# A change to a kernel

A Trainium2 kernel in raw Bass. Each change is traced through the code before it is run; then its result is given, and at the end why.

## The inputs

From the reference program:

~~~python
kernel_name = 'mk_early_fusion_d1_tok_img1024_r4_daef81'
~~~

The reference program's inputs, by name, type and shape:

~~~text
x: float32 [8, 1, 256, 256]
txt: float32 [8, 77, 256]
L0_attn_log_neg_real: float32 [64]
L0_attn_imag: float32 [64]
L0_attn_B_mat: float32 [64, 256]
L0_attn_C_mat: float32 [256, 64]
L0_attn_D: float32 [256]
L0_attn_gamma: float32 [256]
L0_attn_beta: float32 [256]
L0_ffn_gate_w: float32 [8, 256]
L0_ffn_gate_b: float32 [8]
L0_ffn_w1: float32 [8, 256, 1024]
L0_ffn_b1: float32 [8, 1024]
L0_ffn_w2: float32 [8, 1024, 256]
L0_ffn_b2: float32 [8, 256]
~~~

## The kernel

This version passes the check below. Parts that the changes do not touch are left out, as marked.

~~~python
from contextlib import ExitStack
import concourse.bass as bass
from concourse import mybir
F32, F16, BF16 = mybir.dt.float32, mybir.dt.float16, mybir.dt.bfloat16
I32, U32 = mybir.dt.int32, mybir.dt.uint32
ALU, ACT, AX = mybir.AluOpType, mybir.ActivationFunctionType, mybir.AxisListType
P = 128
BATCH, IMG, TXT, D = 8, 256, 77, 256
L = IMG + TXT
NTOK = BATCH * L
NTXT = BATCH * TXT
IMG_TILES = BATCH * IMG // P
TXT_TILES = -(-NTXT // P)
TXT_LAST = NTXT - (TXT_TILES - 1) * P
NT = IMG_TILES + TXT_TILES
STATE = 64
E, HID, TOPK = 8, 1024, 2
KD, KH = D // P, HID // P
SLOT_TILES = (TOPK * NTOK + E * (P - 1)) // P
ROWS = NTOK + P
MID = NTOK // 2
XW = D + E
EPS = 1e-5
TWO_PI = 6.283185307179586
PI_A = 6.28125
PI_B = 0.0019350051879882812
PI_C = TWO_PI - PI_A - PI_B
ROUND = 12582912.0
X_SCALE = 2.0 ** 9
TINY = 2.0 ** -60
BST_RING = 8
UNROLL = 20
PEEL = 2
LOOPS = (SLOT_TILES - PEEL - 4) // UNROLL
REST = range(PEEL + LOOPS * UNROLL, SLOT_TILES)
X_RING = 5
PACK = 8
def build(nc, t, out):
    with ExitStack() as ctx:
        def sb(name, shape, dt=F32):
            return ctx.enter_context(nc.sbuf_tensor(name, shape, dt))
        def sem(name):
            return ctx.enter_context(nc.semaphore(name))
# ... lines 44 to 53 left out
        ARENA = 18216
# ... lines 55 to 74 left out
        def w_buf(e):
            return e % 2 if e < E - 1 else 0
        def w_turn(e):
            return e // 2 + 1 if e < E - 1 else E // 2 + 1
        def w1_stage(e):
            return w1_buf[w_buf(e)]
        def w2_stage(e):
            return w2_buf[w_buf(e)]
# ... lines 83 to 113 left out
        pick = [take(NT, E) for _ in range(2)]
        slot_f, tile_f = take(TOPK, NT), take(TOPK, NT)
        picked = take(E, NT, dt=BF16, bytes_each=2)
        assert cursor[0] <= tables_end
        cursor[0] = 0
        onehot_slot = take(2 * NT, P, dt=F16, bytes_each=2)
        onehot_tile = take(2 * NT, SLOT_TILES, dt=F16, bytes_each=2)
        cursor[0] = 0
        h_act = [take(HID) for _ in range(2)]
# ... lines 123 to 131 left out
        iota_slot = sb("iota_slot", [P, P], F16)
        iota_tile = sb("iota_tile", [P, SLOT_TILES])
        token_val = sb("token_val", [P, NT])
        valid = sb("valid", [P, NT])
        prefix_w = sb("prefix_w", [P, P], BF16)
# ... lines 137 to 146 left out
        tr = [sb(f"tr{i}", [P, NT]) for i in range(3)]
        within_f = sb("within_f", [P, TOPK, NT], F16)
        ssm = sb("ssm", [P, 40])
        wmax = sb("wmax", [P, E, 3])
# ... lines 151 to 156 left out
        bank = [ctx.enter_context(nc.psum_tensor(f"bank{i}", [P, 512], F32)) for i in range(8)]
# ... lines 158 to 162 left out
        xn_dram = nc.dram_tensor("xn_rows", [ROWS, XW], F32, kind="Internal").ap()
# ... lines 164 to 168 left out
        v_step = sem("v_step")
# ... lines 170 to 187 left out
        y_psum, y_read = sem("y_psum"), sem("y_read")
        beta_done, txt_beta = sem("beta_done"), sem("txt_beta")
        angle_done, factors_done = sem("angle_done"), sem("factors_done")
        decay_done = sem("decay_done")
# ... lines 192 to 203 left out
        picked_done, rank_psum = sem("picked_done"), sem("rank_psum")
        onehots_done, onehot_pool, slot_psum = sem("onehots_done"), sem("onehot_pool"), sem("slot_psum")
        slots_done = sem("slots_done")
        b2_in = sem("b2_in")
        held = sem("held")
        x_idx, y_idx = sem("x_idx"), sem("y_idx")
        tile_onehot = sem("tile_onehot")
        x_here = [sem(f"x_here{i}") for i in range(X_RING)]
        x_turned = sem("x_turned")
# ... lines 213 to 218 left out
        TXTG = "text"
        PARTS = {"t0": (0, 2), "t1": (2, 4), "t2": (4, 5)}
        BACKS = {b + 1: [b] for b in range(BATCH)}
        for part, (k0, k1) in PARTS.items():
            BACKS[-(-min(k1 * P, NTXT) // TXT)].append(part)
        BACK = [g for step in sorted(BACKS) for g in BACKS[step]]
        FRONT = [TXTG] + list(range(BATCH))
        def group(g):
            if g == TXTG:
                return TXT_TILES, IMG_TILES, h_txt, u_txt
            if g in PARTS:
                k0, k1 = PARTS[g]
                return k1 - k0, IMG_TILES + k0, h_txt[:, k0:k1, :], u_txt[:, k0:k1, :]
            return 2, 2 * g, h[g % 3], u[g % 3]
        def f_no(g):
            return 1 if g in PARTS else FRONT.index(g) + 1
        def b_no(g):
            return BACK.index(g) + 1
        def segments(g):
            k0, k1 = PARTS[g]
            for k in range(k0, k1):
                for b in range(BATCH):
                    lo, hi_ = max(k * P, b * TXT), min((k + 1) * P, (b + 1) * TXT)
                    if lo < hi_:
                        yield k, lo - k * P, hi_ - k * P, b * L + IMG + lo - b * TXT
        N_SEG = sum(len(list(segments(g))) for g in PARTS)
        def wait_rows_out(eng):
            for i in range(3):
                eng.wait_ge(h1_out[i], 16 * len(range(i, BATCH, 3)))
                eng.wait_ge(xn_out[i], 16 * len(range(i, BATCH, 3)))
            eng.wait_ge(rest_out, 16 * (2 + 2 * N_SEG))
        def over_slots(x):
            return x.rearrange("p (a j) -> p a j", a=1).broadcast_to([P, NT, SLOT_TILES])
        def per_token(x):
            return x.rearrange("p (t a) -> p t a", a=1).broadcast_to([P, NT, SLOT_TILES])
        block = ctx.enter_context(nc.Block())
        @block.sync
        def _(sp):
            sp.dma_start(small[:, 0:16], t["cols"]).then_inc(cols_in, 16)
            def load_x(b):
                if b >= 1:
                    sp.wait_ge(diffs_done, b)
                sp.dma_start(x_top, t["x"][b, 0:IMG, :].rearrange("(k p) w -> p k w", p=P)).then_inc(x_in, 16)
                sp.dma_start(x_below, t["x"][b, 1:IMG + 1, :].rearrange("(k p) w -> p k w", p=P)).then_inc(x_in, 16)
            def frees(e):
                return e - 1 if e < E - 1 else e
            def load_w1(e):
                if e >= 2:
                    sp.wait_ge(lo1_done, frees(e))
                sp.dma_start(w1_stage(e), t["w1"][e].rearrange("(k p) h -> p k h", p=P)).then_inc(w1_in[w_buf(e)], 16)
            def load_w2(e):
                if e >= 2:
                    sp.wait_ge(lo2_done, frees(e))
                sp.dma_start(w2_stage(e), t["w2"][e].rearrange("(k p) o -> p k o", p=P)).then_inc(w2_in[w_buf(e)], 16)
# ... lines 273 to 284 left out
            sp.dma_start(xn_dram[NTOK:ROWS, :], zeros).then_inc(rest_out, 16)
            for name, dst in (("gateb_row", gateb_row), ("iota_slot", iota_slot[:, :]), ("iota_tile", iota_tile[:, :]),
                              ("token_val", token_val[:, :]), ("valid", valid[:, :]), ("prefix_w", prefix_w[:, :]),
                              ("ones_w", ones_w[:, :]), ("desc", desc[:, :]), ("pad_row", pad_row[:, :]),
                              ("ones_f", ones_f[:, :])):
                sp.dma_start(dst, t[name]).then_inc(consts2_in, 16)
            def store(g, dst, src, txt_src, ready, signal):
                sp.wait_ge(ready, b_no(g))
                if g in PARTS:
                    for k, p0, p1, row in segments(g):
                        sp.dma_start(dst[row:row + p1 - p0, 0:D], txt_src[p0:p1, k, :]).then_inc(rest_out, 16)
                else:
                    sp.dma_start(dst[L * g:L * g + IMG, 0:D].rearrange("(k p) d -> p k d", p=P),
                                 src(g)).then_inc(signal[g % len(signal)], 16)
            for step in range(BATCH + 2):
                if step + 2 < BATCH:
                    load_x(step + 2)
                for g in BACKS.get(step - 1, []):
                    store(g, xn_dram, lambda b: u[b % 3], u_txt, xn_done, xn_out)
                nxt = step + 2 if step + 2 < E - 1 else E - 1 if step == E - 2 else None
                if nxt is not None:
                    load_w1(nxt)
                    load_w2(nxt)
                for g in BACKS.get(step, []):
                    store(g, out, lambda b: h[b % 3], h_txt, h1_done, h1_out)
            sp.wait_ge(gates_done, 1)
# ... lines 311 to 317 left out
        def _(pool):
            G = nc.gpsimd
            n = [0]
            def link(ins):
                n[0] += 1
                ins.then_inc(p_step, 1)
                pool.wait_ge(p_step, n[0])
            def per_column(x, k):
                return x.rearrange("p (a d) -> p a d", a=1).broadcast_to([P, k, D])
            G.memset(h_txt[96:P, TXT_TILES - 1, :], 0.0).then_inc(txt_zeroed, 1)
            pool.wait_ge(txt_zeroed, 1)
            G.memset(zeros, 0.0).then_inc(zeroed, 1)
            pool.wait_ge(zeroed, 1)
            link(G.memset(turned_txt[:, NTXT:], 0.0))
            link(G.memset(mhalf[:, :], -0.5))
            def rstd_of(g, which, no):
                k, t0, _, _ = group(g)
                pool.wait_ge(stats_done[which], no)
                link(G.tensor_scalar(vpe[:, which, t0:t0 + k], mv[:, which, t0:t0 + k, 1], EPS, None, ALU.add))
                ins = G.tensor_tensor(rstd[:, which, t0:t0 + k], vpe[:, which, t0:t0 + k], mhalf[:, 0:k], ALU.pow)
                if which == 1 or g == TXTG:
                    ins.then_inc(rstd_done[which], 1)
                    return
                link(ins)
                link(G.tensor_scalar(vpe[:, which, t0:t0 + k], mv[:, which, t0:t0 + k, 0], -1.0, None, ALU.mult))
                G.tensor_tensor(shift[:, which // 2, t0:t0 + k], vpe[:, which, t0:t0 + k], rstd[:, which, t0:t0 + k],
                                ALU.mult).then_inc(rstd_done[which], 1)
            def diffs(b):
                pool.wait_ge(x_in, 32 * (b + 1))
                if b >= 1:
                    pool.wait_ge(sum_done, b)
                G.tensor_tensor(corner[:, 0, :, :], x_top[:, :, 0:D], x_below[:, :, 1:D + 1], ALU.subtract)
                G.tensor_tensor(corner[:, 1, :, :], x_below[:, :, 0:D], x_top[:, :, 1:D + 1],
                                ALU.subtract).then_inc(diffs_done, 1)
            def sums(b):
                pool.wait_ge(abs_done, b + 1)
                if b >= 3:
                    pool.wait_ge(h1_out[b % 3], 16 * (b // 3))
                    pool.wait_ge(xn_done, b_no(b - 3))
                G.tensor_tensor(h[b % 3], corner[:, 0, :, :], corner[:, 1, :, :], ALU.add).then_inc(sum_done, 1)
            def add_beta(g):
                k, _, hg, _ = group(g)
                pool.wait_ge(u_done, f_no(g))
                G.tensor_tensor(hg, hg, per_column(beta_row, k), ALU.add
                                ).then_inc(txt_beta if g == TXTG else beta_done, 1)
            def turn(b):
                pool.wait_ge(state_done, b + 1)
                if b >= 1:
                    pool.wait_ge(y_psum, b_no(b - 1))
                link(G.tensor_tensor(turned, state[:, 0:IMG], out_table[:, 0:IMG], ALU.mult))
                G.tensor_tensor(turned_txt[:, TXT * b:TXT * (b + 1)], state[:, IMG:L], out_table[:, IMG:L],
                                ALU.mult).then_inc(turned_done, 1)
            def factors():
                def col(i):
                    return ssm[:, i:i + 1]
                def op(dst, x, y, alu):
                    link(G.tensor_tensor(dst, x, y, alu))
                q, r, cos_1, sin_1 = col(0), col(1), col(5), col(4)
                theta, top, bottom = small[:, 1:2], small[:, 2:3], small[:, 3:4]
                re, im, den, cr, ci, tmp = (col(i) for i in (10, 11, 12, 13, 14, 15))
                pool.wait_ge(angle_done, 1)
                op(re, cos_1, r, ALU.mult)
                link(G.tensor_scalar(re, re, -1.0, None, ALU.add))
                op(im, sin_1, r, ALU.mult)
                op(den, q, q, ALU.mult)
                op(tmp, theta, theta, ALU.mult)
                op(den, den, tmp, ALU.add)
                op(den, den, mhalf[:, 0:1], ALU.pow)
                op(den, den, den, ALU.mult)
                op(cr, im, theta, ALU.mult)
                op(tmp, re, q, ALU.mult)
                op(cr, cr, tmp, ALU.subtract)
                op(cr, cr, den, ALU.mult)
                op(ci, im, q, ALU.mult)
                op(tmp, re, theta, ALU.mult)
                op(ci, ci, tmp, ALU.add)
                op(ci, ci, den, ALU.mult)
                link(G.tensor_scalar(ci, ci, -1.0, None, ALU.mult))
                op(col(16), ci, bottom, ALU.mult)
                op(tmp, cr, top, ALU.mult)
                op(col(16), col(16), tmp, ALU.add)
                op(col(17), ci, top, ALU.mult)
                op(tmp, cr, bottom, ALU.mult)
                G.tensor_tensor(col(17), col(17), tmp, ALU.subtract).then_inc(factors_done, 1)
            def largest(e):
                pool.wait_ge(squares_done, 2 * (e + 1))
                if e == 0:
                    pool.wait_ge(b1_max, 1)
                G.partition_all_reduce(wmax_all[:, e, :], wmax[:, e, :], P,
                                       bass.bass_isa.ReduceOp.max).then_inc(max_all, 1)
            diffs(0)
            sums(0)
            rstd_of(TXTG, 0, 1)
            diffs(1)
            rstd_of(0, 0, 2)
            factors()
            link(G.memset(decay, 1.0))
            G.tensor_scalar(decay, decay, ssm[:, 1:2], None, ALU.mult).then_inc(decay_done, 1)
            pool.wait_ge(consts_in, 16 * N_CONST)
            flat_diag = diag.rearrange("p k c -> p (k c)")
            link(G.tensor_scalar(flat_diag, flat_diag, 1.0, None, ALU.add))
            G.tensor_tensor(diag, diag, ident[:, :].rearrange("p (a c) -> p a c", a=1).broadcast_to([P, KD, P]),
                            ALU.mult).then_inc(diag_done, 1)
            sums(1)
            add_beta(TXTG)
            largest(0)
            for step in range(BATCH + 1):
                front, backs = step < BATCH, BACKS.get(step, [])
                if front:
                    add_beta(step)
                for g in backs:
                    rstd_of(g, 1, b_no(g))
                if 0 < step and step + 1 < BATCH:
                    sums(step + 1)
                if front:
                    turn(step)
                for g in backs:
                    rstd_of(g, 2, b_no(g))
                if step + 1 < BATCH:
                    rstd_of(step + 1, 0, f_no(step + 1))
                if step + 1 < E - 1:
                    largest(step + 1)
                if step == E - 1:
                    largest(E - 1)
                if step + 2 < BATCH:
                    diffs(step + 2)
            pool.wait_ge(consts2_in, 16 * N_CONST2)
            pool.wait_ge(tile_onehot, 1)
            k2 = slice(NT, 2 * NT)
            G.tensor_tensor(onehot_tile[:, k2, :], onehot_tile[:, k2, :], per_token(token_val[:, :]),
                            ALU.mult).then_inc(onehot_pool, 1)
            def hold():
                pool.sem_inc(held, 1)
            def gather_x(j, r):
                G.tensor_copy(token_index[:, r:r + 1], slot_token[:, bass.ds(j, 1)]).then_inc(x_idx, 1)
                pool.wait_ge(x_idx, j + 1)
                hold()
                G.indirect_dma_start(x_slot[r], None, xn_dram,
                                     bass.IndirectOffsetOnAxis(ap=token_index[:, r:r + 1], axis=0)
                                     ).then_inc(x_here[r], 16)
            def scatter(j, s, first=False):
                column = token_index[:, X_RING + s:X_RING + s + 1]
                G.tensor_copy(column, slot_token[:, bass.ds(j, 1)]).then_inc(y_idx, 1)
                pool.wait_ge(y_idx, j + 1)
                hold()
                pool.wait_ge(y_done, j + 1)
                hold()
                if not first:
                    pool.wait_ge(y_out, j * 16)
                    hold()
                G.indirect_dma_start(out, bass.IndirectOffsetOnAxis(ap=column, axis=0),
                                     y_gated[s], None, compute_op=ALU.add).then_inc(y_out, 16)
            def pool_step(j, s, r, first=False, x=True):
                if x:
                    gather_x(j + X_RING - 1, (r + X_RING - 1) % X_RING)
                scatter(j, s, first)
            pool.wait_ge(slots_done, 1)
            wait_rows_out(pool)
            pool.wait_ge(gates_out, 16 * (BATCH + N_SEG))
            for j in range(X_RING - 1):
                gather_x(j, j)
            for j in range(PEEL):
                pool_step(j, j, j, first=j == 0)
            with pool.Fori(0, LOOPS) as i:
                for k in range(UNROLL):
                    pool_step(i * UNROLL + (PEEL + k), k % 2, (PEEL + k) % X_RING)
            for j in REST:
                pool_step(j, j % 2, j % X_RING, x=j + X_RING - 1 < SLOT_TILES)
            pool.wait_ge(y_out, 16 * SLOT_TILES)
        @block.scalar
        def _(act):
            A = nc.scalar
            n = [0]
            def link(ins):
                n[0] += 1
                ins.then_inc(a_step, 1)
                act.wait_ge(a_step, n[0])
# ... lines 495 to 502 left out
            def absolute(b):
                act.wait_ge(diffs_done, b + 1)
                A.activation(corner, corner, ACT.Abs).then_inc(abs_done, 1)
            def copy_ut_txt():
                for i in range(KD * 2):
                    kd, part = i // 2, i % 2
                    lo, hi_ = (0, 4) if part == 0 else (4, 5)
                    act.wait_ge(ut_txt, i + 1)
                    A.activation(u_t_txt[:, kd, lo:hi_, :], ps_ut[:, 0:(hi_ - lo) * P].rearrange(
                        "p (a c) -> p a c", c=P), ACT.Copy).then_inc(ut_txt_done, 1)
            def copy_ut(b):
                act.wait_ge(ut_psum, f_no(b))
                if b >= 1:
                    act.wait_ge(y_psum, b_no(b - 1))
                A.activation(u_t, ps_ut[:, :].rearrange("p (k a c) -> p k a c", k=KD, a=2),
                             ACT.Copy).then_inc(ut_done, 1)
            def normalise1(b):
                _, t0, hb, ub = group(b)
                act.wait_ge(rstd_done[0], f_no(b))
                if b >= 3:
                    act.wait_ge(xn_out[b % 3], 16 * (b // 3))
                    act.wait_ge(xnt_psum, b_no(b - 3))
                for a in range(2):
                    ins = A.activation(ub[:, a, :], hb[:, a, :], ACT.Identity, bias=shift[:, 0, t0 + a:t0 + a + 1],
                                       scale=rstd[:, 0, t0 + a:t0 + a + 1])
                ins.then_inc(u_done, 1)
            def normalise3(g):
                k, t0, hg, ug = group(g)
                act.wait_ge(rstd_done[2], b_no(g))
                for a in range(k):
                    ins = A.activation(ug[:, a, :], hg[:, a, :], ACT.Identity, bias=shift[:, 1, t0 + a:t0 + a + 1],
                                       scale=rstd[:, 2, t0 + a:t0 + a + 1])
                ins.then_inc(xn_done, 1)
            def copy_xnt(g):
                k = group(g)[0]
                i = b_no(g)
                act.wait_ge(xnt_psum, i)
                if i > 1:
                    act.wait_ge(logits_done, i - 1)
                src = ps_xnt[:, :].rearrange("p (k a c) -> p k a c", k=KD, a=2)
                A.activation(xn_t[:, :, 0:k, :], src[:, :, 0:k, :], ACT.Copy).then_inc(xnt_done, 1)
            def square_sums(e, which):
                if which == 0:
                    act.wait_ge(w1_in[w_buf(e)], 16 * w_turn(e))
                    A.activation(w1_parts[:, e, 0], w1_stage(e), ACT.Square,
                                 accum_out=wmax[:, e, 0:1]).then_inc(squares_done, 1)
                else:
                    act.wait_ge(w2_in[w_buf(e)], 16 * w_turn(e))
                    A.activation(w2_parts[:, e, :, 0, :], w2_stage(e), ACT.Square,
                                 accum_out=wmax[:, e, 1:2]).then_inc(squares_done, 1)
            def high1(e):
                act.wait_ge(scale_done, e + 1)
                A.activation(w1_parts[:, e, 0], w1_stage(e), ACT.Copy, scale=wsc[:, e, 0:1]).then_inc(hi1_done, 1)
            def high2(e):
                A.activation(w2_parts[:, e, :, 0, :], w2_stage(e), ACT.Copy, scale=wsc[:, e, 1:2]).then_inc(hi2_done, 1)
# ... lines 558 to 563 left out
            for step in range(BATCH + 2):
                e = step if step < E - 1 else E - 1 if step == BATCH else None
                sq = step + 1 if step + 1 < E - 1 else E - 1 if step == E - 1 else None
                if step == 0:
                    copy_ut(0)
# ... lines 569 to 573 left out
                if step == BATCH:
                    for g in BACKS[step - 1]:
                        normalise3(g)
                        copy_xnt(g)
                if e is not None:
                    high1(e)
                if step > BATCH:
                    for g in BACKS[BATCH]:
                        normalise3(g)
                    copy_xnt(BACKS[BATCH][0])
                    high2(E - 1)
                    for g in BACKS[BATCH][1:]:
                        copy_xnt(g)
                if 0 < step < BATCH:
                    copy_ut(step)
                if step < BATCH:
                    for g in BACKS.get(step - 1, []):
                        normalise3(g)
                if 0 < step and step + 1 < BATCH:
                    absolute(step + 1)
                if e is not None and step < BATCH:
                    high2(e)
                before = BACKS.get(step - 1, []) if step < BATCH else []
                for g in before[:1]:
                    copy_xnt(g)
# ... lines 599 to 606 left out
            act.wait_ge(gates_done, 1)
            for g in PARTS:
                for k, p0, p1, row in segments(g):
                    act.dma_start(xn_dram[row:row + p1 - p0, D:XW], r_a[p0:p1, IMG_TILES + k, :]).then_inc(gates_out, 16)
            def hold():
                act.sem_inc(held, 1)
            def x_high(j, s):
                act.wait_ge(x_turned, j + 1)
                A.activation(x_hi[s], ps_x[s][:, 0:D].rearrange("p (k c) -> p k c", k=KD), ACT.Copy,
                             scale=X_SCALE).then_inc(xhi_done, 1)
            def relu(j, s, half, e):
                act.wait_ge(mm1_done, j * 2 + (half + 1))
                hold()
                for c in range(4 * half, 4 * half + 4):
                    ins = A.activation(h_act[s][:, c * P:(c + 1) * P],
                                       ps_h[s][half][:, (c % 4) * P:(c % 4 + 1) * P], ACT.Relu,
                                       bias=b1_scaled[:, bass.ds(e, 1), c], scale=hsc[:, 2, bass.ds(e, 1)])
                ins.then_inc(relu_done, 1)
            def act_step(j, s, x=True):
                e = act.value_load(tile_expert[0:1, bass.ds(j, 1)], min_val=0, max_val=E - 1)
                relu(j, s, 0, e)
                relu(j, s, 1, e)
                if x:
                    x_high(j + 2, s)
# ... lines 631 to 641 left out
        def _(pe):
            def turn_txt():
                pe.wait_ge(u_done, 1)
                for i in range(KD * 2):
                    kd, part = i // 2, i % 2
                    lo, hi_ = (0, 4) if part == 0 else (4, 5)
                    if i:
                        pe.wait_ge(ut_txt_done, i)
# ... lines 650 to 655 left out
            def turn_u(b):
                pe.wait_ge(u_done, f_no(b))
                if b >= 1:
                    pe.wait_ge(ut_done, b)
                for kd in range(KD):
                    for a in range(2):
                        ins = pe.transpose(ps_ut[:, (2 * kd + a) * P:(2 * kd + a + 1) * P],
                                           u[b % 3][:, a, kd * P:(kd + 1) * P], ident[:, :])
                ins.then_inc(ut_psum, 1)
            def project_in(b):
                pe.wait_ge(ut_done, b + 1)
                if b >= 1:
                    pe.wait_ge(drive_done, b)
                for kd in range(KD):
                    pe.matmul(ps_v[:, 0:IMG], b_t[:, kd, :], u_t[:, kd, :, :].rearrange("p a c -> p (a c)"),
                              start=(kd == 0), stop=(kd == KD - 1))
                flat = u_t_txt.rearrange("p k a c -> p k (a c)")
                for kd in range(KD):
                    ins = pe.matmul(ps_v[:, IMG:L], b_t[:, kd, :], flat[:, kd, TXT * b:TXT * (b + 1)],
                                    start=(kd == 0), stop=(kd == KD - 1))
                ins.then_inc(v_psum, 1)
            def project_out(g):
                i = b_no(g) - 1
                k = group(g)[0]
                if g in PARTS:
                    k0, k1 = PARTS[g]
                    src, u_src = turned_txt[:, k0 * P:k1 * P], u_t_txt[:, :, k0:k1, :]
                    pe.wait_ge(turned_done, -(-min(k1 * P, NTXT) // TXT))
                else:
                    src, u_src = turned, u_t
                    pe.wait_ge(turned_done, g + 1)
# ... lines 687 to 692 left out
                    pe.matmul(ps_y[i % 2][:, a * D:(a + 1) * D], src[:, a * P:(a + 1) * P], c_t,
                              start=True, stop=False, skip_group_check=True)
                    for kd in range(KD):
                        ins = pe.matmul(ps_y[i % 2][:, a * D + kd * P:a * D + (kd + 1) * P], u_src[:, kd, a, :],
                                        diag[:, kd, :], start=False, stop=(kd == KD - 1), skip_group_check=True)
                ins.then_inc(y_psum, 1)
            def logits(g):
                i = b_no(g)
                k, t0, _, xn = group(g)
                pe.wait_ge(xn_done, i)
                if i > 1:
                    pe.wait_ge(xnt_done, i - 1)
                for kd in range(KD):
                    for a in range(k):
                        ins = pe.transpose(ps_xnt[:, (2 * kd + a) * P:(2 * kd + a + 1) * P],
                                           xn[:, a, kd * P:(kd + 1) * P], ident[:, :])
                ins.then_inc(xnt_psum, 1)
                pe.wait_ge(xnt_done, i)
                for a in range(k):
                    for kd in range(KD):
                        ins = pe.matmul(ps_logit[:, (t0 + a) * E:(t0 + a + 1) * E], xn_t[:, kd, a, :], gate_t[:, kd, :],
                                        start=(kd == 0), stop=(kd == KD - 1))
                ins.then_inc(logits_done, 1)
            pe.wait_ge(consts_in, 16 * N_CONST)
            turn_txt()
            for step in range(BATCH + 2):
                if step < BATCH:
                    turn_u(step)
                    project_in(step)
                for g in BACKS.get(step - 1, []):
                    logits(g)
                for g in BACKS.get(step + 1, []):
                    project_out(g)
            pe.wait_ge(consts2_in, 16 * N_CONST2)
            pe.wait_ge(picked_done, 1)
            flat = picked.rearrange("p e t -> p (e t)")
            pe.matmul(ps_rank[:, 0:NT * E], prefix_w[:, :], flat, start=True, stop=True)
            pe.matmul(ps_rank[:, NT * E:2 * NT * E], ones_w[:, :], flat, start=True, stop=True).then_inc(rank_psum, 1)
            pe.wait_ge(onehots_done, 1)
            for k in range(2 * NT):
                if k == NT:
                    pe.wait_ge(onehots_done, 2)
                    pe.wait_ge(onehot_pool, 1)
                if k == NT + 2 * NT // 3:
                    pe.wait_ge(onehots_done, 3)
                ins = pe.matmul(ps_slot[:, 0:SLOT_TILES], onehot_slot[:, k, :], onehot_tile[:, k, :],
                                start=(k == 0), stop=(k == 2 * NT - 1))
            ins.then_inc(slot_psum, 1)
            def turn_x(j, s, r, cycle):
                pe.wait_ge(x_here[r], cycle * 16 + 16)
                for kd in range(KD):
                    ins = pe.transpose(ps_x[s][:, kd * P:(kd + 1) * P], x_slot[r][:, kd * P:(kd + 1) * P], ident[:, :])
                ins.then_inc(x_turned, 1)
            def pack(j):
                return pe.value_load(tile_packed[0:1, bass.ds(j, 1)], min_val=0, max_val=E ** PACK - 1)
            def lowest(packed):
                return pe.snap(packed % E, min_val=0, max_val=E - 1)
            def dropped(packed):
                return pe.snap(packed // E, min_val=0, max_val=E ** (PACK - 1) - 1)
            def start1(j):
                pe.wait_ge(xlo_done, j + 1)
            def chunk1(s, e, c):
                o = ps_h[s][c // 4][:, (c % 4) * P:(c % 4 + 1) * P]
                cols = slice(c * P, (c + 1) * P)
                for kd in range(KD):
                    hi_w = w1_parts[:, bass.ds(e, 1), 0, kd, cols].rearrange("p a c -> p (a c)")
                    lo_w = w1_parts[:, bass.ds(e, 1), 1, kd, cols].rearrange("p a c -> p (a c)")
                    pe.matmul(o, hi_w, x_hi[s][:, kd, :], start=(kd == 0), stop=False)
                    pe.matmul(o, hi_w, x_lo[s][:, kd, :], start=False, stop=False)
                    ins = pe.matmul(o, lo_w, x_hi[s][:, kd, :], start=False, stop=(kd == KD - 1))
                if c % 4 == 3:
                    ins.then_inc(mm1_done, 1)
            def start2(j, half):
                pe.wait_ge(split_done, j * 2 + (half + 1))
            def chunk2(s, e, c):
                both = w2_parts[:, bass.ds(e, 1), c, :, :].rearrange("p a k o -> p (a k o)")
                hi_w = w2_parts[:, bass.ds(e, 1), c, 0, :].rearrange("p a o -> p (a o)")
                pe.matmul(ps_out[s][:, 0:2 * D], h_hi[s][:, c, :], both, start=(c == 0), stop=False,
                          skip_group_check=True)
                ins = pe.matmul(ps_out[s][:, 0:D], h_lo[s][:, c, :], hi_w, start=False, stop=(c == KH - 1),
                                skip_group_check=True)
                if c == KH - 1:
                    ins.then_inc(mm2_done, 1)
            def pe_step(j, s, r, cycle, e2, e1, x=True):
                if e1 is not None:
                    start1(j + 1)
                for c in range(KH):
                    if e1 is not None:
                        chunk1(1 - s, e1, c)
                    if c % (KH // 2) == 0:
                        start2(j, c // (KH // 2))
                    chunk2(s, e2, c)
                    if c == 1 and x:
                        turn_x(j + 2, s, r, cycle)
# ... lines 787 to 819 left out
        def _(dve):
            V = nc.vector
            n = [0]
            def link(ins):
                n[0] += 1
                ins.then_inc(v_step, 1)
                dve.wait_ge(v_step, n[0])
            def col(i):
                return ssm[:, i:i + 1]
# ... lines 829 to 831 left out
            link(V.tensor_scalar(col(22), col(22), ROUND, None, ALU.subtract))
            link(V.scalar_tensor_tensor(col(23), col(22), -PI_A, theta, ALU.mult, ALU.add))
            link(V.scalar_tensor_tensor(col(23), col(22), -PI_B, col(23), ALU.mult, ALU.add))
            link(V.scalar_tensor_tensor(col(23), col(22), -PI_C, col(23), ALU.mult, ALU.add))
            link(V.tensor_scalar(col(20), col(23), 0.5, None, ALU.mult))
            V.tensor_scalar(col(21), col(20), TWO_PI / 4, None, ALU.add).then_inc(trig_in, 1)
            def stats(g, which, src):
                k, t0, _, _ = group(g)
                for a in range(k):
                    ins = V.bn_stats(bst[:, which, (t0 + a) % BST_RING, :], src[:, a, :])
                link(ins)
                for a in range(k):
                    ins = V.bn_aggr(mv[:, which, t0 + a, :], bst[:, which, (t0 + a) % BST_RING, :])
                ins.then_inc(stats_done[which], 1)
            def limit(b):
                dve.wait_ge(sum_done, b + 1)
                V.tensor_scalar(h[b % 3], h[b % 3], 1.0, None, ALU.min).then_inc(h_done, 1)
                dve.wait_ge(h_done, b + 1)
            def normalise_text():
                dve.wait_ge(rstd_done[0], 1)
                for a in range(TXT_TILES):
                    k = IMG_TILES + a
                    ins = V.tensor_scalar(u_txt[:, a, :], h_txt[:, a, :], mv[:, 0, k, 0:1], rstd[:, 0, k:k + 1],
                                          ALU.subtract, ALU.mult)
                ins.then_inc(u_done, 1)
            def centre(g):
                k, t0, _, ug = group(g)
                dve.wait_ge(y_psum, b_no(g))
                x = ps_y[(b_no(g) - 1) % 2][:, 0:k * D].rearrange("p (a d) -> p a d", d=D)
                stats(g, 1, x)
                dve.wait_ge(stats_done[1], b_no(g))
                for a in range(k):
                    ins = V.scalar_tensor_tensor(ug[:, a, :], x[:, a, :], mv[:, 1, t0 + a, 0:1], gamma_row,
                                                 ALU.subtract, ALU.mult)
                ins.then_inc(y_read, 1)
            def add_h(g):
                k, t0, hg, ug = group(g)
                dve.wait_ge(rstd_done[1], b_no(g))
                if g in PARTS:
                    dve.wait_ge(txt_beta, 1)
                else:
                    dve.wait_ge(beta_done, g + 1)
                dve.wait_ge(y_read, b_no(g))
                for a in range(k):
                    ins = V.scalar_tensor_tensor(hg[:, a, :], ug[:, a, :], rstd[:, 1, t0 + a:t0 + a + 1], hg[:, a, :],
                                                 ALU.mult, ALU.add)
                ins.then_inc(h1_done, 1)
            def stats2(g):
                dve.wait_ge(h1_done, b_no(g))
                stats(g, 2, group(g)[2])
            def recur(b):
                dve.wait_ge(v_psum, b + 1)
                if b == 0:
                    dve.wait_ge(tables_done, 1)
                    dve.wait_ge(decay_done, 1)
                V.tensor_tensor(drive, ps_v[:, 0:L], in_table, ALU.mult).then_inc(drive_done, 1)
                dve.wait_ge(drive_done, b + 1)
                if b >= 1:
                    dve.wait_ge(turned_done, b)
                V.tensor_tensor_scan(state, decay, drive, 0.0, ALU.mult, ALU.add).then_inc(state_done, 1)
            def largest_b1():
                link(V.tensor_tensor(b1_scaled[:, :, :], b1_cols[:, :, :], b1_cols[:, :, :], ALU.mult))
                V.tensor_reduce(wmax[:, :, 2], b1_scaled[:, :, :], AX.X, ALU.max).then_inc(b1_max, 1)
            def scale(e):
                dve.wait_ge(max_all, e + 1)
                link(V.tensor_scalar(pow2[:, e, :].bitcast(I32), wmax_all[:, e, :].bitcast(I32), 1, 0x7F800000,
                                     ALU.logical_shift_right, ALU.bitwise_and))
                link(V.tensor_scalar(pow2[:, e, :], pow2[:, e, :], 2.0 ** (64 - 13), TINY * 2.0 ** -13,
                                     ALU.mult, ALU.max))
                V.reciprocal(wsc[:, e, :], pow2[:, e, :]).then_inc(scale_done, 1)
            def low1(e):
                dve.wait_ge(hi1_done, e + 1)
                V.scalar_tensor_tensor(w1_parts[:, e, 1], w1_stage(e), wsc[:, e, 0:1], w1_parts[:, e, 0],
                                       ALU.mult, ALU.subtract).then_inc(lo1_done, 1)
            def low2(e):
                dve.wait_ge(hi2_done, e + 1)
                V.scalar_tensor_tensor(w2_parts[:, e, :, 1, :], w2_stage(e), wsc[:, e, 1:2], w2_parts[:, e, :, 0, :],
                                       ALU.mult, ALU.subtract).then_inc(lo2_done, 1)
            def tables():
# ... lines 911 to 960 left out
            dve.wait_ge(txt_in, 32)
            stats(TXTG, 0, h_txt)
            limit(0)
            stats(0, 0, h[0])
# ... lines 965 to 976 left out
            for step in range(1, BATCH + 1):
                backs = BACKS.get(step, [])
                for g in backs:
                    centre(g)
# ... lines 981 to 1000 left out
            def over_e(x):
                return x.rearrange("p (t a) -> p t a", a=1).broadcast_to([P, NT, E])
            def over_t(x):
                return x.rearrange("p (a e) -> p a e", a=1).broadcast_to([P, NT, E])
# ... lines 1005 to 1010 left out
            dve.wait_ge(shifted, 1)
            link(V.scalar_tensor_tensor(r_c, r_a, 0.0, over_t(desc[:, :]), ALU.is_equal, ALU.mult))
            link(V.tensor_reduce(tr[0][:, :], r_c, AX.X, ALU.max))
            link(V.tensor_tensor(pick[0], r_c, over_e(tr[0][:, :]), ALU.is_equal))
            dve.wait_ge(exped, 1)
            link(V.scalar_tensor_tensor(r_c, pick[0], -2.0, r_b, ALU.mult, ALU.add))
            link(V.tensor_reduce(tr[0][:, :], r_c, AX.X, ALU.max))
            link(V.tensor_tensor(r_a, r_c, over_e(tr[0][:, :]), ALU.is_equal))
            link(V.tensor_tensor(r_a, r_a, over_t(desc[:, :]), ALU.mult))
            link(V.tensor_reduce(tr[0][:, :], r_a, AX.X, ALU.max))
            link(V.tensor_tensor(pick[1], r_a, over_e(tr[0][:, :]), ALU.is_equal))
            link(V.tensor_tensor(r_c, pick[0], pick[1], ALU.add))
            V.tensor_tensor(picked.rearrange("p e t -> p t e"), r_c, over_e(valid[:, :]),
                            ALU.mult).then_inc(picked_done, 1)
            link(V.tensor_reduce(tr[0][:, :], r_b, AX.X, ALU.add))
            link(V.reciprocal(tr[1][:, :], tr[0][:, :]))
            link(V.tensor_tensor(r_b, r_b, over_e(tr[1][:, :]), ALU.mult))
            V.tensor_tensor(r_a, r_b, r_c, ALU.mult).then_inc(gates_done, 1)
            dve.wait_ge(gates_done, 1)
            dve.wait_ge(rank_psum, 1)
            total = ps_rank[:, NT * E:2 * NT * E]
            cum, before = cmp8[:, 0:NT, :].rearrange("p a b -> p (a b)"), cmp8[:, NT:2 * NT, :].rearrange("p a b -> p (a b)")
            link(V.tensor_tensor_scan(cum, ones_f[:, :], total, 0.0, ALU.mult, ALU.add))
            link(V.tensor_tensor(before, cum, total, ALU.subtract))
            cum_e = cum.rearrange("p (e t) -> p e t", t=NT)
            before_e = before.rearrange("p (e t) -> p e t", t=NT)
            count, tiles, tiles_cum, base = (small[:, 32 + E * i:32 + E * (i + 1)] for i in range(4))
            link(V.tensor_tensor(count, cum_e[:, :, NT - 1], before_e[:, :, 0], ALU.subtract))
            link(V.tensor_scalar(tiles, count, 1.0 / P, 127.0 / 256.0, ALU.mult, ALU.add))
            link(V.tensor_scalar(tiles, tiles, ROUND, ROUND, ALU.add, ALU.subtract))
            link(V.tensor_tensor_scan(tiles_cum, ones_f[:, 0:E], tiles, 0.0, ALU.mult, ALU.add))
            link(V.tensor_tensor(base, tiles_cum, tiles, ALU.subtract))
            link(V.scalar_tensor_tensor(base, base, float(P), before_e[:, :, 0], ALU.mult, ALU.subtract))
            link(V.tensor_tensor(before, before, ps_rank[:, 0:NT * E], ALU.add))
            slot_of = r_c[:, :, :]
            link(V.tensor_tensor(slot_of, before_e.rearrange("p e t -> p t e"), over_t(base), ALU.add))
            for c in range(TOPK):
                link(V.tensor_tensor(pick[c][:, :, :], pick[c][:, :, :], slot_of, ALU.mult))
                link(V.tensor_reduce(slot_f[:, c, :], pick[c][:, :, :], AX.X, ALU.add))
            link(V.tensor_scalar(tile_f, slot_f, 1.0 / P, -127.0 / 256.0, ALU.mult, ALU.add))
            link(V.tensor_scalar(tile_f, tile_f, ROUND, ROUND, ALU.add, ALU.subtract))
            V.scalar_tensor_tensor(within_f[:, :, :], tile_f, -float(P), slot_f,
                                   ALU.mult, ALU.add)
            def slot_onehot(c, t0, t1):
                n = t1 - t0
                return V.tensor_tensor(onehot_slot[:, c * NT + t0:c * NT + t1, :],
                                       iota_slot[:, :].rearrange("p (a r) -> p a r", a=1).broadcast_to([P, n, P]),
                                       within_f[:, c, t0:t1].rearrange("p (t a) -> p t a", a=1)
                                       .broadcast_to([P, n, P]), ALU.is_equal)
            V.tensor_tensor(onehot_tile[:, NT:2 * NT, :], over_slots(iota_tile[:, :]), per_token(tile_f[:, 1, :]),
                            ALU.is_equal).then_inc(tile_onehot, 1)
            link(V.tensor_tensor(onehot_tile[:, 0:NT, :], over_slots(iota_tile[:, :]), per_token(tile_f[:, 0, :]),
                                 ALU.is_equal))
            V.tensor_tensor(onehot_tile[:, 0:NT, :], onehot_tile[:, 0:NT, :], per_token(token_val[:, :]), ALU.mult)
            slot_onehot(0, 0, NT).then_inc(onehots_done, 1)
            slot_onehot(1, 0, 2 * NT // 3).then_inc(onehots_done, 1)
            slot_onehot(1, 2 * NT // 3, NT).then_inc(onehots_done, 1)
            link(V.tensor_tensor(cmp8, iota_tile[:, :].rearrange("p (t a) -> p t a", a=1)
                                 .broadcast_to([P, SLOT_TILES, E]),
                                 tiles_cum.rearrange("p (a e) -> p a e", a=1).broadcast_to([P, SLOT_TILES, E]),
                                 ALU.is_ge))
            ends, ends2 = small[:, 128:128 + SLOT_TILES + PACK], small[:, 64:64 + SLOT_TILES + PACK]
            link(V.memset(small[:, 64:192], 0.0))
            link(V.tensor_reduce(ends[:, 0:SLOT_TILES], cmp8, AX.X, ALU.add))
            link(V.tensor_scalar(ends[:, 0:SLOT_TILES], ends[:, 0:SLOT_TILES], float(E - 1), None, ALU.min))
            V.tensor_copy(tile_expert[:, :], ends[:, 0:SLOT_TILES])
            n4, n2 = SLOT_TILES + PACK // 2, SLOT_TILES + PACK - 2
            link(V.scalar_tensor_tensor(ends2[:, 0:n2], ends[:, 1:n2 + 1], float(E), ends[:, 0:n2], ALU.mult, ALU.add))
            link(V.scalar_tensor_tensor(ends[:, 0:n4], ends2[:, 2:n4 + 2], float(E ** 2), ends2[:, 0:n4],
                                        ALU.mult, ALU.add))
            V.scalar_tensor_tensor(tile_packed[:, :], ends[:, 4:SLOT_TILES + 4], float(E ** 4), ends[:, 0:SLOT_TILES],
                                   ALU.mult, ALU.add)
            dve.wait_ge(slot_psum, 1)
            val, is_pos, is_pad = ps_slot[:, 0:SLOT_TILES], small[:, 192:192 + SLOT_TILES], small[:, 256:256 + SLOT_TILES]
            tok = small[:, 320:320 + SLOT_TILES]
            link(V.tensor_scalar(is_pos, val, 0.0, None, ALU.is_gt))
            link(V.tensor_scalar(is_pad, val, 0.0, pad_row[:, 0:1], ALU.is_equal, ALU.mult))
            link(V.scalar_tensor_tensor(tok, val, float(MID), is_pos, ALU.add, ALU.subtract))
            V.tensor_tensor(slot_token[:, :], tok, is_pad, ALU.add).then_inc(slots_done, 1)
            def x_low(j, s):
                dve.wait_ge(xhi_done, j + 1)
                V.scalar_tensor_tensor(x_lo[s], ps_x[s][:, 0:D].rearrange("p (k c) -> p k c", k=KD), X_SCALE, x_hi[s],
                                       ALU.mult, ALU.subtract).then_inc(xlo_done, 1)
            def split(j, s, half):
                dve.wait_ge(relu_done, j * 2 + (half + 1))
                a = h_act[s][:, half * 512:(half + 1) * 512].rearrange("p (k c) -> p k c", c=P)
                k = slice(4 * half, 4 * half + 4)
                V.tensor_copy(h_hi[s][:, k, :], a).then_inc(hi_done, 1)
                dve.wait_ge(hi_done, j * 2 + (half + 1))
                V.tensor_tensor(h_lo[s][:, k, :], a, h_hi[s][:, k, :], ALU.subtract).then_inc(split_done, 1)
            def scale_y(j, s, e):
                y_scale = hsc[:, 3, bass.ds(e, 1)]
                dve.wait_ge(mm2_done, j + 1)
                V.scalar_tensor_tensor(y_slot[s], ps_out[s][:, D:2 * D], y_scale,
                                       b2_rows[:, bass.ds(e, 1), :].rearrange("p a d -> p (a d)"),
                                       ALU.mult, ALU.add).then_inc(y_half, 1)
                dve.wait_ge(y_half, j + 1)
                V.scalar_tensor_tensor(y_slot[s], ps_out[s][:, 0:D], y_scale, y_slot[s],
                                       ALU.mult, ALU.add).then_inc(y_scaled, 1)
            def gate_y(j, s, r, e, early=False):
                dve.wait_ge(y_scaled, j + 1)
                if not early:
                    dve.wait_ge(y_out, j * 16 - 16)
                V.tensor_scalar(y_gated[s], y_slot[s], x_slot[r][:, bass.ds(e + D, 1)], None,
                                ALU.mult).then_inc(y_done, 1)
            def dve_step(j, s, r, early=False, nxt=True, x=True, nxt2=True):
                e = dve.value_load(tile_expert[0:1, bass.ds(j, 1)], min_val=0, max_val=E - 1)
                scale_y(j, s, e)
                if nxt:
                    split(j + 1, 1 - s, 1)
                gate_y(j, s, r, e, early)
                if x:
                    x_low(j + 3, 1 - s)
                if nxt2:
                    split(j + 2, s, 0)
# ... lines 1126 to 1140 left out
def kernel(x, txt, L0_attn_log_neg_real, L0_attn_imag, L0_attn_B_mat, L0_attn_C_mat, L0_attn_D, L0_attn_gamma,
# ... lines 1142 to 1148 left out
    def rows(v):
        return np.broadcast_to(a(v).reshape(1, -1), (P, a(v).size)).copy()
# ... lines 1151 to 1160 left out
    cols[:, 0] = np.tile(a(L0_attn_log_neg_real), 2)
    cols[:, 1] = np.tile(a(L0_attn_imag), 2)
    cols[:, 2] = half
    cols[:, 3] = ~half
    ts = {
# ... lines 1166 to 1176 left out
        "iota_slot": rows(np.arange(P, dtype=np.float16)),
        "iota_tile": rows(np.arange(SLOT_TILES, dtype=f)),
        "token_val": np.where(real, np.where(tok < MID, tok - MID, tok - MID + 1), 0).astype(f),
        "valid": real.astype(f),
        "prefix_w": np.triu(np.ones((P, P)), 1).astype(ml_dtypes.bfloat16),
# ... lines 1182 to 1189 left out
    aps = {k: nc.dram_tensor(f"in_{k}", v.shape, mybir.dt.from_np(v.dtype), kind="ExternalInput").ap()
           for k, v in ts.items()}
    out = nc.dram_tensor("out", (ROWS, D), F32, kind="ExternalOutput").ap()
# ... lines 1193 to 1196 left out
~~~

## The check

Each version is built for the chip and then run in the instruction-level simulator with its race detector on. The run must end, and the outputs must be finite and agree with the reference within bounds. A version can fail by a data race, a semaphore race, a deadlock, NaN or inf, wrong values, a read of memory that it has not written, or a refusal by the build. The simulator fills memory that was never written with NaN and refuses most reads of bytes that still belong to an earlier tile. The race detector takes semaphore waits and drains, with what follows from them, as order. Queue order serves between TensorE's matmuls and transposes, except in the row-tile case below; on another engine it does not order a compute instruction's write after an earlier compute instruction's read, whatever the distance. It also counts as data races, when nothing orders them, two engines on one PSUM bank and 32-partition quadrant, reads included; two matmuls from different row tiles of one tiling mode into one bank and quadrant; and two Pool instructions in which different Q7 cores both read or both write the same 16 partitions, the cores being counted from each operand's start partition. A wait on an engine's compute instruction covers its earlier compute instructions. Most reads of SBUF or PSUM bytes last written under another tensor's name are refused, padding included.

## Change 1, to the kernel above

~~~diff
--- before.py
+++ after.py
@@ -359,7 +359,7 @@
                 k, _, hg, _ = group(g)
                 pool.wait_ge(u_done, f_no(g))
                 G.tensor_tensor(hg, hg, per_column(beta_row, k), ALU.add
-                                ).then_inc(txt_beta if g == TXTG else beta_done, 1)
+                                ).then_inc(txt_beta if g in PARTS else beta_done, 1)
             def turn(b):
                 pool.wait_ge(state_done, b + 1)
                 if b >= 1:
@@ -419,7 +419,6 @@
             G.tensor_tensor(diag, diag, ident[:, :].rearrange("p (a c) -> p a c", a=1).broadcast_to([P, KD, P]),
                             ALU.mult).then_inc(diag_done, 1)
             sums(1)
-            add_beta(TXTG)
             largest(0)
             for step in range(BATCH + 1):
                 front, backs = step < BATCH, BACKS.get(step, [])
@@ -441,11 +440,15 @@
                     largest(E - 1)
                 if step + 2 < BATCH:
                     diffs(step + 2)
+                for g in BACKS.get(step + 1, []):
+                    if g in PARTS:
+                        add_beta(g)
             pool.wait_ge(consts2_in, 16 * N_CONST2)
-            pool.wait_ge(tile_onehot, 1)
-            k2 = slice(NT, 2 * NT)
-            G.tensor_tensor(onehot_tile[:, k2, :], onehot_tile[:, k2, :], per_token(token_val[:, :]),
-                            ALU.mult).then_inc(onehot_pool, 1)
+            for c in range(TOPK):
+                pool.wait_ge(tile_onehot, c + 1)
+                k = slice(c * NT, (c + 1) * NT)
+                G.tensor_tensor(onehot_tile[:, k, :], onehot_tile[:, k, :], per_token(token_val[:, :]),
+                                ALU.mult).then_inc(onehot_pool, 1)
             def hold():
                 pool.sem_inc(held, 1)
             def gather_x(j, r):
@@ -729,10 +732,11 @@
             pe.matmul(ps_rank[:, 0:NT * E], prefix_w[:, :], flat, start=True, stop=True)
             pe.matmul(ps_rank[:, NT * E:2 * NT * E], ones_w[:, :], flat, start=True, stop=True).then_inc(rank_psum, 1)
             pe.wait_ge(onehots_done, 1)
+            pe.wait_ge(onehot_pool, 1)
             for k in range(2 * NT):
                 if k == NT:
                     pe.wait_ge(onehots_done, 2)
-                    pe.wait_ge(onehot_pool, 1)
+                    pe.wait_ge(onehot_pool, 2)
                 if k == NT + 2 * NT // 3:
                     pe.wait_ge(onehots_done, 3)
                 ins = pe.matmul(ps_slot[:, 0:SLOT_TILES], onehot_slot[:, k, :], onehot_tile[:, k, :],
@@ -868,7 +872,7 @@
                 k, t0, hg, ug = group(g)
                 dve.wait_ge(rstd_done[1], b_no(g))
                 if g in PARTS:
-                    dve.wait_ge(txt_beta, 1)
+                    dve.wait_ge(txt_beta, list(PARTS).index(g) + 1)
                 else:
                     dve.wait_ge(beta_done, g + 1)
                 dve.wait_ge(y_read, b_no(g))
@@ -1049,19 +1053,17 @@
                 link(V.tensor_reduce(slot_f[:, c, :], pick[c][:, :, :], AX.X, ALU.add))
             link(V.tensor_scalar(tile_f, slot_f, 1.0 / P, -127.0 / 256.0, ALU.mult, ALU.add))
             link(V.tensor_scalar(tile_f, tile_f, ROUND, ROUND, ALU.add, ALU.subtract))
-            V.scalar_tensor_tensor(within_f[:, :, :], tile_f, -float(P), slot_f,
-                                   ALU.mult, ALU.add)
+            link(V.scalar_tensor_tensor(within_f[:, :, :], tile_f, -float(P), slot_f,
+                                        ALU.mult, ALU.add))
             def slot_onehot(c, t0, t1):
                 n = t1 - t0
                 return V.tensor_tensor(onehot_slot[:, c * NT + t0:c * NT + t1, :],
                                        iota_slot[:, :].rearrange("p (a r) -> p a r", a=1).broadcast_to([P, n, P]),
                                        within_f[:, c, t0:t1].rearrange("p (t a) -> p t a", a=1)
                                        .broadcast_to([P, n, P]), ALU.is_equal)
-            V.tensor_tensor(onehot_tile[:, NT:2 * NT, :], over_slots(iota_tile[:, :]), per_token(tile_f[:, 1, :]),
-                            ALU.is_equal).then_inc(tile_onehot, 1)
-            link(V.tensor_tensor(onehot_tile[:, 0:NT, :], over_slots(iota_tile[:, :]), per_token(tile_f[:, 0, :]),
-                                 ALU.is_equal))
-            V.tensor_tensor(onehot_tile[:, 0:NT, :], onehot_tile[:, 0:NT, :], per_token(token_val[:, :]), ALU.mult)
+            for c in range(TOPK):
+                V.tensor_tensor(onehot_tile[:, c * NT:(c + 1) * NT, :], over_slots(iota_tile[:, :]),
+                                per_token(tile_f[:, c, :]), ALU.is_equal).then_inc(tile_onehot, 1)
             slot_onehot(0, 0, NT).then_inc(onehots_done, 1)
             slot_onehot(1, 0, 2 * NT // 3).then_inc(onehots_done, 1)
             slot_onehot(1, 2 * NT // 3, NT).then_inc(onehots_done, 1)
~~~

### Trace

1. The hunks in order.
 - `add_beta`: the semaphore choice becomes `txt_beta if g in PARTS`. It touches `h_txt`, `beta_row`, `txt_beta`, `beta_done`.
 - Pool prologue: `add_beta(TXTG)` is dropped.
 - Pool step loop: at its end, `add_beta(g)` runs for each text part in `BACKS.get(step + 1, [])`.
 - Pool tail: the product with `token_val` runs for both halves of `onehot_tile`, waiting `tile_onehot` c+1 and raising `onehot_pool` twice.
 - PE: a new wait `onehot_pool` 1 before the first matmul, and 2 at k == NT.
 - DVE `add_h`: the wait on `txt_beta` becomes index + 1.
 - DVE one-hots: `within_f` becomes linked, the two `onehot_tile` compares become a loop without a link, and the DVE multiply by `token_val` is removed.

2. Schedule numbers. TXT = 77 and NTXT = 616. t0 ends at 256, and ceil(256/77) = 4. t1 ends at 512, giving 7. t2 ends at min(640, 616) = 616, giving 8. So BACKS is 1:[0], 2:[1], 3:[2], 4:[3,t0], 5:[4], 6:[5], 7:[6,t1], 8:[7,t2].
 The Pool loop runs step 0 to 8. Step 0 sees BACKS[1] = [0], with no part. Step 3 sees [3,t0] and adds t0. Step 6 adds t1, step 7 adds t2, and step 8 asks for BACKS[9], which is empty. Each part is added exactly once, in the order t0, t1, t2, which is also the order of `list(PARTS)`.

3. Does every `add_h` wait get met by the right increment? `dve.wait_ge(txt_beta, list(PARTS).index(g) + 1)` asks 1, 2, 3. Pool alone raises `txt_beta`, in the same order. For image groups `g in PARTS` is false for an integer, so `beta_done` still rises once per `add_beta(step)`, and `add_h` waits g + 1. No call with TXTG remains, so the text sum never lands in `beta_done`.

4. Can the later placement lock? `add_h(t1)` first waits `rstd_done[1]` for `b_no(t1)`, which Pool raises in `rstd_of(g, 1, ...)` of step 7. The add for t1 stands at the end of step 6, ahead of that on Pool's queue. Likewise t0 is added at the end of step 3 before step 4's rstd, and t2 at the end of step 7 before step 8's. The add itself waits only `u_done` for `f_no(g)` = 1. By step 3 Pool has already passed `add_beta(3)` with `u_done` >= 5. There is no cycle: no DVE step is asked for something Pool reaches later than before the rstd that DVE already needs.

5. Is the in-place add ordered against other users of `h_txt`? Earlier readers are `stats(TXTG, 0, h_txt)` and `normalise_text`, both on DVE. The latter ends with `ins.then_inc(u_done, 1)`, and a wait on that instruction covers the earlier DVE ones.
 Could the threshold 1 be met by an Act `normalise1` increment instead? Pool has earlier waited through f_no(3) = 5 in `add_beta(3)`. Act's increments for images 0 to 3 are four, so the fifth must include the text one, or Act's `normalise1(4)`. That one needs `rstd_done[0]` >= 6, from `rstd_of(4, 0, f_no(4))`, which Pool issues in step 3 after `add_beta(3)`. Act cannot therefore supply five, and the text increment is contained in the count.

6. Slices: t0 uses `h_txt[:, 0:2, :]`, t1 uses 2:4, t2 uses 4:5, with `per_column(beta_row, k)` of k = 2, 2, 1. The shapes match. While Pool adds t1, DVE may be in `add_h(t0)` or a store may read t0; those are other columns of the tile. Stores read `h_txt[p0:p1, k, :]` only after `h1_done`, which follows `add_h`, which follows `txt_beta`. The padding rows of the last tile were zeroed on Pool under `h_txt` and waited with `txt_zeroed`. `beta_row` arrives among constants whose DMA lines are left out; Pool still waits `consts_in` before the first add.
 Different Q7 cores: each operand starts at partition 0, so core k keeps its own partitions, as the Trainium skill's GPSIMD page describes. No cross-core sharing arises.

7. Now the one-hots. DVE writes half 0 (tiles 0:21) with `tile_onehot` = 1, then half 1 (21:42) with 2. Both read `tile_f`, whose last write is linked, and `iota_tile`, loaded constants. Half 0 and half 1 are disjoint, so no link between them is needed.
 Pool, c = 0: waits 1, multiplies 0:21 in place, and raises `onehot_pool` to 1. c = 1: waits 2, multiplies 21:42, and raises it to 2. DVE does not touch `onehot_tile` afterwards in the printed lines, so nothing competes with Pool's write.

8. Did the removed link guard something? It stood on the DVE half-0 compare. It ordered that compare before the multiply, which is gone, and it also covered the unlinked `within_f` write before `slot_onehot` read it. The new `link(V.scalar_tensor_tensor(within_f...))` now gives that order itself. `v_step` gains one increment and loses one, so later counts stay the same. The later `link(V.tensor_tensor(cmp8, ...))` covers the unlinked one-hots.

9. PE: first `onehots_done` 1, then `onehot_pool` 1, so matmuls k = 0 to 20 read the multiplied half 0 and `onehot_slot` 0:21. At k = 21 it waits `onehots_done` 2 and `onehot_pool` 2, so half 1 is multiplied. At k = 21 + 14 = 35, `onehots_done` 3 covers slots 35:42. `slot_onehot(1, 0, 14)` covers 21:35. Every read is gated by its writer.
 Before, half 0's multiply was implied by `onehots_done`; that implication is now supplied by `onehot_pool` 1.

10. Could Pool and DVE block each other here? Pool reaches the tail after step 8 and waits `consts2_in` and `tile_onehot`. DVE, from `shifted` up to the one-hots, needs `exped`, `rank_psum` and its own steps, none of them from this Pool tail. PE needs `picked_done` and then the two Pool products. DVE waits `slot_psum` after issuing all the one-hots. The chain is straight.

11. Values and legality. The Pool product is F16 times F32 into F16 SBUF, the same operand kinds as half 1 had. `token_val` runs from -1332 to 1332, which fp16 holds exactly since it is below 2048. No PSUM operand is given to Pool.
 Arena reuse: `h_act` lies over the arena from cursor 0. Its first write comes from `relu`, after `mm1_done`, which needs gathered rows, hence `slots_done`, hence `slot_psum`, hence every PE read and both Pool products. `take` is partly left out, but `tile_f` could not overlap `onehot_tile` there: half 1 was written before half 0 read `tile_f` in the passing code, and the allocation is unchanged.

12. Weighing: no fault was met. The riskiest new access is PE's read of half 0 after Pool's in-place product. It is closed by `pe.wait_ge(onehot_pool, 1)`, with `pool.wait_ge(tile_onehot, c + 1)` behind it. The other is the late beta add, closed by the indexed `txt_beta` wait. The forecast is that the version passes.

Verdict before the run: it passes the check (chance of passing: 93 in 100).

### Result

The version passed the check.

## Why change 1 passed

A near version failed with a data race:

~~~text
RaceCondition: Single-core race (core 0)
READ(within_f) without proper synchronization with prior op WRITE(within_f) which is DVE instruction #339, but this READ is only synchronized with DVE instructions through #338.
Prior Instruction I-13541 : DVE TensorScalarPtr wait:S[v_step]>=129 out=[dt.float16@within_f_set:[[42, 128], [1, 42]]] in=[dt.float32@arena_set+15358:[[18216, 128], [1, 42]], -128, dt.float32@arena_set+15316:[[18216, 128], [1, 42]]] op0=AluOpType.mult reverse0=False op1=AluOpType.add reverse1=False apply_transpose=False is_tensor_scalar_addr=False is_scalar_tensor_tensor=True is_tensor_tensor_scan=False negate_second_output=False 
[cut]
~~~

From that version to this one:

~~~diff
--- before.py
+++ after.py
@@ -1054,6 +1054,6 @@
             link(V.tensor_scalar(tile_f, slot_f, 1.0 / P, -127.0 / 256.0, ALU.mult, ALU.add))
             link(V.tensor_scalar(tile_f, tile_f, ROUND, ROUND, ALU.add, ALU.subtract))
-            V.scalar_tensor_tensor(within_f[:, :, :], tile_f, -float(P), slot_f,
-                                   ALU.mult, ALU.add)
+            link(V.scalar_tensor_tensor(within_f[:, :, :], tile_f, -float(P), slot_f,
+                                        ALU.mult, ALU.add))
             def slot_onehot(c, t0, t1):
                 n = t1 - t0
~~~

The change takes away the link on the half-0 `onehot_tile` compare. That link ordered the compare before DVE's own multiply. It also stood after the `within_f` write and before `slot_onehot`, so a wait on it covered that write. With the multiply moved to Pool, only the second duty remains. `link(V.scalar_tensor_tensor(within_f[:, :, :], ...))` now carries it.

The near version differs in that line alone. Its message names the pair: the prior write is DVE instruction #339, `within_f`, and the read is synchronised only through #338. Of the printed lines, `slot_onehot` is what reads `within_f`. The two compares between carry `tile_onehot` increments, but DVE waits on neither. In the kernel before the change, the old link supplied the order.

The rule comes from the message and the check: a DVE read after a DVE write of the same bytes needs a wait or an explicit drain. The Trainium skill's VectorE page agrees that the DRAIN after every DVE op does not make this safe, but adds that one intervening DVE op removed the stale read. Two compares intervene in the near version, so harm on a chip is not shown (not run).

The moved multiply holds through `pool.wait_ge(tile_onehot, c + 1)` and `pe.wait_ge(onehot_pool, 1)`, and the text adds through the indexed `txt_beta` wait.

The trace in hindsight. The forecast was right. One clause of step 6 is false, without harm: DVE cannot be in `add_h(t0)` while Pool adds t1, because by then Pool has waited `stats_done[2]` in `rstd_of(g, 2, b_no(g))` for t0, and `stats2` raises that only after its wait on `h1_done`. The point about separate columns still serves for the store. Step 8 decided the case: it saw that the removed link "also covered the unlinked `within_f` write", exactly the pair in the message. Steps 3 to 5 and 9 close the other moved waits, and their counts recompute: NT 21, thresholds at k = 21 and 35, `u_done` 5.

Step 11 rests partly on the left-out `take`. Its reason, "half 1 was written before half 0 read `tile_f`", covers the old order only; the new order needs half 0 clear of `tile_f[:, 1, :]`. The message goes far to settle that: `tile_f` lies at arena+15358, while the one-hots, taken from cursor 0, need 2688 + 1029 = 3717 four-byte words, which keeps them clear if cursor 0 is the start of the arena, as the left-out `take` decides. Step 6 leaves `beta_row`'s load to lines left out; the pass settles it for the simulator.

To carry over. When a change removes a waited-on VectorE instruction or its wait, list every earlier read and write on that engine which the wait also covered, and find the line that now orders each one before the later reads or writes that conflict with it.
